# A change to a kernel

A Trainium2 kernel in raw Bass. Each change is traced through the code before it is run; then its result is given, and at the end why.

## The inputs

From the reference program:

~~~python
kernel_name = 'mk_perceiver_d1_seqx_r2_f409d2'
~~~

The reference program's inputs, by name, type and shape:

~~~text
x: float32 [32, 32, 1024]
ctx_2048: float32 [32, 257, 1024]
mask_BxS2_bk0: bool [32, 257]
L0_attn_Wq: float32 [1024, 1024]
L0_attn_Wk: float32 [1024, 1024]
L0_attn_Wv: float32 [1024, 1024]
L0_attn_Wo: float32 [1024, 1024]
L0_ffn_w_gate: float32 [4096, 1024]
L0_ffn_w_up: float32 [4096, 1024]
L0_ffn_w_down: float32 [1024, 4096]
~~~

## The kernel

This version passes the check below. Parts that the changes do not touch are left out, as marked.

~~~python
from contextlib import ExitStack
import concourse.bass as bass
from concourse import mybir
ALU = mybir.AluOpType
ACT = mybir.ActivationFunctionType
AX = mybir.AxisListType
F32 = mybir.dt.float32
F32R = mybir.dt.float32r
U8 = mybir.dt.uint8
P = 128
B, S, D, M = 32, 32, 1024, 257
MB = M // P * P
MT = MB // P
NT = B * S // P
BT = P // S
# ... lines 16 to 28 left out
RING = 3
# ... lines 30 to 43 left out
def build(nc, x_in, ctx_in, w_in, block_in, mask_in, ext_in, ext_t_in, turned_in, out):
    stack = ExitStack()
    with stack:
# ... lines 47 to 52 left out
        def sem(name):
            return stack.enter_context(nc.semaphore(name))
# ... lines 55 to 71 left out
        ctx0 = sb(a, "ctx0", [P, BT, 2, MT, HALF])
        ctx2 = sb(a, "ctx2", [P, BT, 2, MT, HALF])
        cT = [sb(a, f"cT{i}", [P, BT, 2, MB + 2]) for i in range(RING)]
        ctx1 = sb(a, "ctx1", [P, BT, 2, MT, HALF])
# ... lines 76 to 82 left out
        fill = sb(a, "fill", [P, M])
        sc_sb = sb(a, "sc_sb", [P, M])
        prob = sb(a, "prob", [P, M])
        prob_ext = sb(a, "prob_ext", [P, 1])
        neg_top = sb(a, "neg_top", [P, 1])
        total = sb(a, "total", [P, 1])
        inv = sb(a, "inv", [P, 1])
        inv_valid = sb(a, "inv_valid", [P, 1])
        a.close()
        xT_hi = [None, sb(stack, "xT_hi1", [P, KD, HALF], F32R)]
        xT_lo = [None, sb(stack, "xT_lo1", [P, KD, HALF], F32R)]
        xT_hi[0] = sb(stack, "xT_hi0", [P, KD, HALF], F32R)
        xT_lo[0] = sb(stack, "xT_lo0", [P, KD, HALF], F32R)
        raw.append(sb(stack, "raw1", [P, UNIT]))
        w_hi.append(sb(stack, "w_hi1", [P, UNIT], F32R))
        w_lo.append(sb(stack, "w_lo1", [P, UNIT], F32R))
        raw += [sb(stack, f"raw{i}", [P, UNIT]) for i in (2, 3)]
        s = ExitStack()
        qT = sb(s, "qT", [P, FT, NT * P])
        kT = sb(s, "kT", [P, FT, NT * P])
        v = sb(s, "v", [P, NT, HG * DK])
        att_pair = sb(s, "att_pair", [P, 2, 2, 2, S])
        att_p_pair = sb(s, "att_p_pair", [P, 2, HG, S])
        att_z_pair = sb(s, "att_z_pair", [P, 2, HG, P])
        att_neg_pair = sb(s, "att_neg_pair", [P, 2, HG])
        att_sum_pair = sb(s, "att_sum_pair", [P, 2, HG])
        att_inv_pair = sb(s, "att_inv_pair", [P, 2, HG])
        oT_hi_pair = [sb(s, f"oT_hi{i}", [P, 2, FT, P], F32R) for i in range(2)]
        oT_lo_pair = [sb(s, f"oT_lo{i}", [P, 2, FT, P], F32R) for i in range(2)]
        att = [att_pair[:, i] for i in range(2)]
        att_p = [att_p_pair[:, i] for i in range(2)]
        att_z = [att_z_pair[:, i] for i in range(2)]
        att_neg = [att_neg_pair[:, i] for i in range(2)]
        att_sum = [att_sum_pair[:, i] for i in range(2)]
        att_inv = [att_inv_pair[:, i] for i in range(2)]
        oT_hi = [oT_hi_pair[t // 2 % 2][:, t % 2] for t in range(NT)]
        oT_lo = [oT_lo_pair[t // 2 % 2][:, t % 2] for t in range(NT)]
        s.close()
        w_hi.append(sb(stack, "w_hi2", [P, UNIT], F32R))
        w_lo.append(sb(stack, "w_lo2", [P, UNIT], F32R))
        h_hi = sb(stack, "h_hi", [P, 2, NT * P], F32R)
        h_lo = sb(stack, "h_lo", [P, 2, NT * P], F32R)
        spare = sb(stack, "spare", [P, 3, BLK])
        K4 = 4 * HALF
        t3_hi = sb_at("t3_hi", "raw0", 0, [P, K4], F32R)
        t3_lo = sb_at("t3_lo", "raw1", 0, [P, K4], F32R)
        t2_raw = sb_at("t2_raw", "w_lo0", 0, [P, K4])
        t4_raw = sb_at("t4_raw", "w_lo1", 0, [P, K4])
        t1_raw = sb_at("t1_raw", "raw3", 0, [P, K4])
        KB = 1024
        block_at = [("raw3", 0), ("raw3", 4 * KB), ("raw2", 0), ("raw2", 4 * KB), ("w_hi2", 0), ("w_hi2", 4 * KB),
                    ("h_hi", 0)]
        b_hi = [sb_at(f"b_hi{i}", o, at, [P, BLK], F32R) for i, (o, at) in enumerate(block_at)]
        b_lo = [sb_at(f"b_lo{i}", o, at + 2 * KB, [P, BLK], F32R) for i, (o, at) in enumerate(block_at)]
        raw_at = [("spare", 0), ("spare", 2 * KB), ("spare", 4 * KB), ("xn0", 2 * KB), ("w_lo2", 0), ("w_lo2", 2 * KB)]
        blk = [sb_at(f"blk{i}", o, at, [P, BLK]) for i, (o, at) in enumerate(raw_at)]
        s_sum = sb_at("s_sum", "xn0", 0, [P, BLK])
        t_sum = sb_at("t_sum", "w_lo2", 6 * KB, [P, BLK])
        kept = [sb_at("kept0", "xn1", 0, [P, BLK]), sb_at("kept1", "xn1", 2 * KB, [P, BLK]),
                sb_at("kept2", "w_lo2", 4 * KB, [P, BLK])]
        hid = sb_at("hid", "h_lo", 0, [P, 2, NT * P])
        h_sum = [sb_at(f"h_sum{i}", "h_hi", (4 + 2 * i) * KB, [P, BLK]) for i in range(2)]
# ... lines 145 to 151 stand in the diff
        ext_added = sem("ext_added")
        mask_full = sem("mask_full")
        ext_full = [sem(f"ext_full{i}") for i in range(2)]
        ext_t_full = sem("ext_t_full")
        stored = sem("stored")
        raw_full = [sem(f"raw_full{i}") for i in range(SLOTS)]
        split_done = [sem(f"split_done{i}") for i in range(SLOTS)]
        hi_done = sem("hi_done")
        const_done = sem("const_done")
        dve_first = sem("dve_first")
        dve_own = sem("dve_own")
        next_var_ready = sem("next_var_ready")
        next_scale_ready = sem("next_scale_ready")
        next_ready = sem("next_ready")
        next_psum = sem("next_psum")
        next_act_done = sem("next_act_done")
        next_dve_done = sem("next_dve_done")
        turned_full = [sem(f"turned_full{i}") for i in range(len(LOADED))]
        c_psum = sem("c_psum")
        c_act_done = sem("c_act_done")
        c_dve_done = sem("c_dve_done")
        scores_done = sem("scores_done")
        scores_read = sem("scores_read")
        top_ready = sem("top_ready")
        exp_done = sem("exp_done")
        pt_psum = sem("pt_psum")
        pt_ready = sem("pt_ready")
        readout_done = sem("readout_done")
        readout_free = sem("readout_free")
        var_ready = sem("var_ready")
        pow_done = sem("pow_done")
        mean_scaled = sem("mean_scaled")
        scale_ready = sem("scale_ready")
        xn_ready = sem("xn_ready")
        xt_psum = sem("xt_psum")
        xt_hi_done = sem("xt_hi_done")
        xt_ready = sem("xt_ready")
        q_done = sem("q_done")
        k_done = sem("k_done")
        v_done = sem("v_done")
        q_kept = sem("q_kept")
        k_kept = sem("k_kept")
        v_kept = sem("v_kept")
        att_done = sem("att_done")
        att_read = sem("att_read")
        att_top_ready = sem("att_top_ready")
        att_exp = sem("att_exp")
        att_turned = sem("att_turned")
        z_zero = sem("z_zero")
        pv_done = sem("pv_done")
        oT_hi_done = sem("oT_hi_done")
        oT_ready = sem("oT_ready")
        wo_done = sem("wo_done")
        wo_free = sem("wo_free")
        gate_split = sem("gate_split")
        gu_done = sem("gu_done")
        silu_done = sem("silu_done")
        h_done = sem("h_done")
        h_hi_done = sem("h_hi_done")
        h_ready = sem("h_ready")
        down_done = sem("down_done")
        down_added = sem("down_added")
# ... lines 214 to 239 left out
            return 2 if c % KP == 2 else 3
        def by_pe(c):
            return (c // KP, c % KP) not in LOADED
        def turned_before(c):
            return sum(by_pe(i) for i in range(c))
        def act_before(c):
            return sum(by_act(i) for i in range(c) if by_pe(i))
        def dve_before(c):
            return turned_before(c) * BT - act_before(c)
        ROW_BANKS = (6, 6, 0, 2, 6, 2, 6, 2)
        LAST_READOUT = 0
        def next_bank(t):
            return RO if t < NT - 1 else 2
        def row_buffer(t):
            return xn[0 if t and t % 2 == 0 else 1]
        TURN_BANKS = (2, 2, 2, 2, 2, 2, 2, 6)
        TURN_AFTER = (None, 0, 1, 2, 3, 4, 5, None)
        FIRST_BANKS = ((0, 1, 2, 3), (7, 6, 5, 4))
        Q_BANKS = (5, 4, 1, 0)
        K_BANKS = (2, 3, 6, 7)
        def tile_cols(t):
            return slice(t % 2 * FT * P, (t % 2 + 1) * FT * P)
        PAIR_HEADS = slice(4 * S, 4 * S + 2 * FT * 2 * S)
        VALUE_BANKS = (5, 2, 5, 5)
        PROJECT_BANKS = (6, 2)
        def pair_heads(pair):
            return pair[:, :, :, :].rearrange("p t f (u q) -> p u (t f) q", u=2)
        pair_heads_psum = ps[:, 0:2, PAIR_HEADS].rearrange("p u (a q) -> p u a q", q=2 * S)
        WITH_SCORES = (None, None, 0, 1, 3, 4, 5, 6)
        UNIT_BANKS = (0, 2, 0, 1, 0, 3, 2)
        UNIT_STARTS = (True, True, False, True, False, True, False)
        PARTS = ((0, 0), (1, 1), (1, 0), (0, 1))
        Y = 4
        X = 0
        DOWN_BANKS = (X, Y, X, Y, X, Y, X)
        DOWN_STARTS = (True, True, False, True, False, False, False)
        ADD_TO = ((0, 0), (0, 0), (0, 1), (1, 1), (1, 1), (0, 1), (1, 0))
        ADDED_TWICE = {1: 0, 4: 3, 5: 2}
        def part_of_x(place, q):
            half, col = ADD_TO[place]
            return x[:, half * 4 + 2 * q:half * 4 + 2 * q + 2, col * HALF:(col + 1) * HALF]
        def added(c, place, q):
            return c * ADDS + (FIRST_ADDED - ADDS + 2 * place + q + 1 + (place == 6 and q == 1))
        def w_slot(n):
            return (n if n < 14 else 14 + 2 * (n - 14)) % BLOCK_SLOTS
        def h_slot(k):
            return (15 + 2 * k) % BLOCK_SLOTS
        def raw_of(unit, i):
            return (4 * unit + i) % RAW_SLOTS
        def raw_count(c, unit, i):
            return ((c - 1) * 2 + (1 + (4 * unit + i) // RAW_SLOTS)) * 16
        def hidden(tensor, part):
            i, j = part
            return tensor[:, i, j * HALF:(j + 1) * HALF]
        FIRST_HIDDEN = (0, 2, 1, 3)
        def token_tile(halves, t):
            return halves[t // 4][:, :, t % 4 * P:(t % 4 + 1) * P]
        @block.sync
        def _(sync):
            def context(t, h, b):
                return sync.dma_start(ctx[t % RING][:, b, h, :, :], ctx_in[(t * 2 + h) * BT + b])
            def tile(t):
# ... lines 302 to 308 stand in the diff
                        c = t * KP + j
                        sync.wait_ge(scores_done, c - RING + 1)
                        n = LOADED.index((t, j))
                        sync.dma_start(cT[c % RING][:, :, :, :], turned_in[n]).then_inc(turned_full[n], 16)
            def extra_rows(t):
                sync.dma_start(ext_row[t % 2][:, :], ext_in[t]).then_inc(ext_full[t % 2], 16)
            for b in range(BT):
                context(0, 0, b).then_inc(first_full[0][b], 16)
                if b == 0:
                    sync.dma_start(x[:, 0, :], x_in[:, 0, :]).then_inc(x_full[0], 16)
            for b in range(BT):
                context(0, 1, b).then_inc(first_full[1][b], 16)
            tile(1)
            extra_rows(0)
            tile(2)
            extra_rows(1)
            for t in range(RING, NT):
                sync.wait_ge(readout_done, t - RING + 1)
                sync.dma_start(x[:, t, :], x_in[:, t, :]).then_inc(x_full[t % 4], 16)
                for b in range(BT):
                    context(t, 0, b).then_inc(ctx_full[t % RING][0], 16)
                loaded(t - 1)
                for b in range(BT):
                    context(t, 1, b).then_inc(ctx_full[t % RING][1], 16)
                if t == NT - 1:
                    sync.dma_start(raw[0][:, :], w_in[0]).then_inc(raw_full[0], 16)
                sync.wait_ge(ext_added, t - RING + 1)
                extra_rows(t - 1)
            loaded(NT - 1)
            sync.wait_ge(ext_added, NT - 2)
            extra_rows(NT - 1)
            sync.wait_ge(scores_done, NT * KP)
            sync.dma_start(raw[1][:, :], w_in[1]).then_inc(raw_full[1], 16)
            sync.wait_ge(readout_done, NT)
            for i in (2, 3):
                sync.dma_start(raw[i][:, :], w_in[i]).then_inc(raw_full[i], 16)
            with sync.Fori(1, NG) as g:
                for i in range(SLOTS):
                    sync.wait_ge(split_done[i], g)
                    sync.dma_start(raw[i][:, :], w_in[g * SLOTS + i]).then_inc(raw_full[i], 16)
            for i in range(FFN_SLOTS):
                sync.wait_ge(split_done[i], ATT_USES)
                sync.dma_start(raw[i][:, :], w_in[ATT_PAIRS + i]).then_inc(raw_full[i], 16)
            def blocks(c, first, last):
                for j in range(first, last):
                    slot = j % RAW_SLOTS
                    sync.dma_start(blk[slot][:, :], block_in[(c - 1) * RAW_BLOCKS + j])\
                        .then_inc(blk_full[slot], 16)
            def second_blocks(c):
                sync.wait_ge(sum_done, (c - 1) * 12 + 3)
                blocks(c, 6, 7)
                sync.wait_ge(block_lo, (c - 1) * WB + 5)
                blocks(c, 7, 8)
                sync.wait_ge(block_lo, (c - 1) * WB + 6)
                blocks(c, 8, 9)
                sync.wait_ge(sum_done, (c - 1) * 12 + 4)
                blocks(c, 9, 10)
                sync.wait_ge(sum_done, (c - 1) * 12 + 7)
                blocks(c, 10, 11)
                sync.wait_ge(block_lo, (c - 1) * WB + 12)
                blocks(c, 11, 12)
            sync.wait_ge(wo_done, NG * NT * 2)
# ... lines 371 to 393 left out
                for i in range(4):
                    t = half * 4 + i
                    sync.wait_ge(down_added, added(NC - 1, place, i // 2) - (place == 6 and i == 2))
                    sync.dma_start(out[t * P:(t + 1) * P, cols], x[:, t, cols]).then_inc(stored, 16)
            sync.wait_ge(stored, 16 * 2 * NT)
        @block.gpsimd
        def _(pool):
            pool.memset(ident[:, :], 0.0).then_inc(const_done, 1)
            pool.memset(causal[:, :], 0.0).then_inc(const_done, 1)
            pool.memset(minus_half[:, :], -0.5).then_inc(const_done, 1)
            pool.wait_ge(const_done, 3)
            pool.affine_select(out=ident[:, :], in_=ident[:, :], compare_op=ALU.not_equal, fill=1.0,
                               base=0, pattern=[[-1, P]], channel_multiplier=1).then_inc(const_done, 1)
            for b in range(BT):
                q = slice(b * S, (b + 1) * S)
                pool.wait_ge(const_done, 4 + b)
                pool.affine_select(out=causal[q, :], in_=causal[q, :], compare_op=ALU.is_ge,
                                   fill=CAUSAL_FILL, base=0, pattern=[[-1, S]],
                                   channel_multiplier=1).then_inc(const_done, 1)
            def next_scale(t):
                pool.wait_ge(next_var_ready, t + 1)
                pool.tensor_tensor(rstd_next[:, :], var_next[:, :], minus_half[:, 0:1], ALU.pow)\
                    .then_inc(next_scale_ready, 1)
            def scales(n, t):
                count = (n - 1) * NT + t + 1
                pool.wait_ge(var_ready, count)
                pool.tensor_tensor(rstd[:, t, :], mean_var[:, t, 1:2], minus_half[:, 0:1], ALU.pow)\
                    .then_inc(pow_done, 1)
                pool.wait_ge(pow_done, count)
                pool.tensor_tensor(shift[:, t, :], mean_var[:, t, 0:1], rstd[:, t, :], ALU.mult)\
                    .then_inc(mean_scaled, 1)
                pool.wait_ge(mean_scaled, count)
                pool.tensor_scalar(shift[:, t, :], shift[:, t, :], -1.0, 1.0, ALU.mult, ALU.mult)\
                    .then_inc(scale_ready, 1)
            def weights(slot, pair, wslot):
                pool.wait_ge(hi_done, pair + 1)
                pool.tensor_tensor(w_lo[wslot][:, :], raw[slot][:, :], w_hi[wslot][:, :].bitcast(F32),
                                   ALU.subtract).then_inc(split_done[slot], 1)
            def ext_columns(t, j):
                c = t * KP + j
                if not by_pe(c):
                    return
                if c == 0:
                    pool.wait_ge(ext_t_full, 16)
                pool.wait_ge(c_psum, turned_before(c) * BT + 1)
                pool.tensor_copy(cT[c % RING][:, :, :, MB],
                                 extT[:, 2 * j:2 * j + 2, t * BT:(t + 1) * BT].rearrange("p e b -> p b e"))\
                    .then_inc(ext_column, 1)
            def first_queries(parts):
                pool.wait_ge(hi_done, 1)
                for part in parts:
                    cols = slice(part * HALF, (part + 1) * HALF)
                    ins = pool.tensor_tensor(w_lo[0][:, cols], raw[0][:, cols],
                                             w_hi[0][:, cols].bitcast(F32), ALU.subtract)
                    if part == 3:
                        ins.then_inc(split_done[0], 1)
            def add_extra(t):
                pool.wait_ge(ext_weighted, t + 1)
                for half in range(2):
                    cols = slice(half * HALF, (half + 1) * HALF)
                    ins = pool.tensor_tensor(x[:, t, cols], x[:, t, cols], ext_row[t % 2][:, cols], ALU.add)
# ... lines 455 to 464 stand in the diff
                        ext_columns(t + 1, j)
# ... lines 466 to 474 stand in the diff
                    scales(1, t)
                else:
                    first_queries(range(2, 4))
                    add_extra(t)
                    scales(1, t)
            pool.wait_ge(readout_done, NT)
            pool.wait_ge(wo_free, 2)
            pool.memset(att_z_pair[:, :, :, :], 0.0).then_inc(z_zero, 1)
            with pool.Fori(0, NG - 1) as g:
                for i in range(SLOTS):
                    weights((i + 1) % SLOTS, g * SLOTS + (i + 1), (i + 1) % 2)
            for i in range(1, SLOTS):
                weights(i, (NG - 1) * SLOTS + i, i % 2)
            def first_gate(parts):
                for part in parts:
                    cols = slice(part * HALF, (part + 1) * HALF)
                    ins = pool.tensor_tensor(w_lo[0][:, cols], raw[0][:, cols],
                                             w_hi[0][:, cols].bitcast(F32), ALU.subtract)
                    if part < 3:
                        ins.then_inc(gate_split, 1)
                    else:
                        ins.then_inc(split_done[0], 1)
            for t in range(4):
                scales(2, t)
            pool.wait_ge(hi_done, ATT_PAIRS + 1)
            first_gate(range(0, 2))
            scales(2, 4)
            first_gate(range(2, 4))
            for t in range(5, NT):
                scales(2, t)
            weights(2, ATT_PAIRS + 2, 2)
            def block_split(c, n, src):
                pool.wait_ge(block_hi, (c - 1) * WB + (n + 1))
                slot = w_slot(n)
                pool.tensor_tensor(b_lo[slot][:, :], src[:, :], b_hi[slot][:, :].bitcast(F32),
                                   ALU.subtract).then_inc(block_lo, 1)
            def hidden_split(c, k, src):
                pool.wait_ge(hid_hi, (c - 1) * HB + (k + 1))
                pool.tensor_tensor(b_lo[h_slot(k)][:, :], src, b_hi[h_slot(k)][:, :].bitcast(F32),
                                   ALU.subtract).then_inc(hid_lo_late, 1)
            def combine(dst, one, other, op):
                pool.tensor_tensor(dst[:, :], one[:, :], other[:, :], op).then_inc(sum_done, 1)
            def split_before(c, n):
                pool.wait_ge(block_lo, (c - 1) * WB + n)
            def unit(c, u):
                a11, a21, a22, a12 = [blk[raw_of(u, i)] for i in range(4)]
                for i in range(3):
                    pool.wait_ge(blk_full[raw_of(u, i)], raw_count(c, u, i))
                if u:
                    split_before(c, 7 * u)
                combine(s_sum, a21, a22, ALU.add)
                block_split(c, 7 * u, a11)
                block_split(c, 7 * u + 1, s_sum)
                split_before(c, 7 * u + 2)
                combine(s_sum, s_sum, a11, ALU.subtract)
                combine(a21, a11, a21, ALU.subtract)
                block_split(c, 7 * u + 2, s_sum)
                block_split(c, 7 * u + 3, a12)
                split_before(c, 7 * u + 3)
                combine(s_sum, a12, s_sum, ALU.subtract)
                block_split(c, 7 * u + 4, a21)
# ... lines 536 to 573 left out
        def _(act):
# ... lines 575 to 584 left out
            def context(t, j, batches=range(BT)):
                c = t * KP + j
                if not by_pe(c):
                    return
                for b in batches:
                    if b >= by_act(c):
                        continue
                    act.wait_ge(c_psum, turned_before(c) * BT + b + 1)
                    act.activation(cT[c % RING][:, b, :, 0:MB], ps[:, b, :].rearrange("p (e m) -> p e m", e=2), ACT.Copy)\
                        .then_inc(c_act_done, 1)
# ... lines 595 to 630 left out
            context(0, 2)
            context(0, 3)
            for t in range(NT - 1):
                next_turned(t + 1)
                context(t + 1, 0)
# ... lines 636 to 638 left out
                if t:
                    context(t + 1, 1)
                    probabilities(t)
                else:
                    context(1, 1, range(0, 2))
                    probabilities(0)
                    context(1, 1, range(2, 4))
                weigh_extra(t)
                context(t + 1, 2)
# ... lines 648 to 653 left out
                context(t + 1, 3)
# ... lines 655 to 866 left out
                block_high(c, 20)
                after_down(c, 3)
                hidden_high(c, 6)
                if not last:
                    block_high(c + 1, 0)
                    for place in (4, 5, 6):
                        after_down(c, place)
                        block_high(c + 1, 2 * place - 7)
                        if place < 6:
                            block_high(c + 1, 2 * place - 6)
            first_hidden(0)
            first_hidden(2)
            turned_sum_hi(1, t3_hi[:, :], raw[1][:, :])
            first_hidden(1)
            first_hidden(3)
            turned_sum_hi(2, flat(xT_hi[1][:, 0:4, :]), t1_raw[:, :])
            turned_sum_hi(3, w_hi[0][:, :], t2_raw[:, :])
            act.wait_ge(t_ready, 2)
            block_high(1, 0)
            block_high(1, 1)
            turned_sum_hi(4, w_hi[1][:, :], t4_raw[:, :])
            act.wait_ge(split_done[2], ATT_USES + 1)
            block_high(1, 2)
            block_high(1, 3)
            act.wait_ge(down_done, FIRST_ADDS)
            block_high(1, 4)
            block_high(1, 5)
            with act.Fori(1, NC - 1) as c:
                chunk(c)
            chunk(NC - 1, last=True)
        @block.tensor
        def _(pe):
            def three(dst, stat, moving, start, stop):
                pe.matmul(dst, stat[0], moving[0], start=start, stop=False)
                pe.matmul(dst, stat[0], moving[1], start=False, stop=False)
                return pe.matmul(dst, stat[1], moving[0], start=False, stop=stop)
            def turn(src, banks):
                for k in range(KD):
                    mm = pe.transpose(ps[:, banks + k // 4, (k % 4) * P:(k % 4 + 1) * P],
                                      src[:, k * P:(k + 1) * P], ident[:, :])
                return mm
            def next_turn(t):
                pe.wait_ge(next_ready, t + 1)
                if t == NT - 1:
                    pe.wait_ge(c_act_done, act_before(t * KP))
                    pe.wait_ge(c_dve_done, dve_before(t * KP))
                elif t > 1:
                    pe.wait_ge(readout_free, t - 1)
                elif t == 0:
                    pe.wait_ge(c_act_done, 4)
                turn(xn[0], next_bank(t)).then_inc(next_psum, 1)
            def first_context():
                for b in range(BT):
                    pe.wait_ge(first_full[0][b], 16)
                    for j in range(2):
                        for e in range(2):
                            at = (2 * j + e) * P
                            for m in range(MT):
                                mm = pe.transpose(ps[:, FIRST_BANKS[j][b], e * MB + m * P:e * MB + (m + 1) * P],
                                                  ctx[0][:, b, 0, m, at:at + P], ident[:, :])
                        mm.then_inc(c_psum, 1)
                    for i in range(FILLERS[b]):
# ... lines 929 to 942 stand in the diff
                        if t == NT - 1 and b == next_bank(t) + 1:
                            pe.wait_ge(next_dve_done, NT)
                        if b < by_act(before):
                            pe.wait_ge(c_act_done, act_before(before) + b + 1)
                        else:
                            pe.wait_ge(c_dve_done, dve_before(before) + b - by_act(before) + 1)
                    for e in range(2):
                        at = (2 * j + e) % 4 * P
                        for m in range(MT):
                            mm = pe.transpose(ps[:, b, e * MB + m * P:e * MB + (m + 1) * P],
                                              ctx[t % RING][:, b, j // 2, m, at:at + P], ident[:, :])
                    mm.then_inc(c_psum, 1)
            def scores_of(t, j):
                c = t * KP + j
                if by_pe(c):
                    pe.wait_ge(c_act_done, act_before(max(c + 1, 2)))
                    pe.wait_ge(c_dve_done, dve_before(max(c + 1, 2)))
                    pe.wait_ge(ext_column, turned_before(c + 1))
                else:
                    pe.wait_ge(turned_full[LOADED.index((t, j))], 16)
                if j == 0:
                    pe.wait_ge(next_act_done, t + 1)
                    pe.wait_ge(next_dve_done, t + 1)
                    if t:
                        pe.wait_ge(scores_read, t)
                for e in range(2):
                    k = 2 * j + e
                    for b in range(BT):
                        q = slice(b * S, (b + 1) * S)
                        mm = pe.matmul(ps[q, SC, 0:M], xt[:, k, q], cT[c % RING][:, b, e, 0:M],
                                       start=(k == 0), stop=(k == KD - 1))
                mm.then_inc(scores_done, 1)
            def probabilities(t):
                pe.wait_ge(exp_done, t + 1)
                for m in range(MT):
                    mm = pe.transpose(ps[:, PT, m * P:(m + 1) * P], prob[:, m * P:(m + 1) * P], ident[:, :])
                mm.then_inc(pt_psum, 1)
            def readout(t):
                pe.wait_ge(pt_ready, t + 1)
                if t < NT - 1:
                    pe.wait_ge(next_act_done, t + 2)
                    pe.wait_ge(next_dve_done, t + 2)
                    if t == NT - 2:
                        pe.wait_ge(readout_free, t)
                        pe.wait_ge(xt_ready, 1)
                else:
                    pe.wait_ge(xt_ready, 3)
                bank = RO if t < NT - 1 else LAST_READOUT
                for h in range(2):
                    for m in range(MT):
                        for b in range(BT):
                            q = slice(b * S, (b + 1) * S)
                            mm = pe.matmul(ps[q, bank + h, :], pT[:, m, q], ctx[t % RING][:, b, h, m, :],
                                           start=(m == 0), stop=(m == MT - 1), skip_group_check=True)
                mm.then_inc(readout_done, 1)
            def turn_rows(t):
                pe.wait_ge(xn_ready, t + 1)
                if t < 2:
                    pe.wait_ge(readout_free, 6 + t)
                elif t < 4:
                    pe.wait_ge(c_act_done, act_before(NT * KP))
                    pe.wait_ge(c_dve_done, dve_before(NT * KP))
# ... lines 1005 to 1012 left out
            context(0, 2, range(0, 2))
            scores_of(0, 0)
            context(0, 2, range(2, 3))
            scores_of(0, 1)
            context(0, 2, range(3, 4))
            context(0, 3)
            scores_of(0, 2)
            scores_of(0, 3)
            for t in range(NT - 1):
                next_turn(t + 1)
                context(t + 1, 0)
                if t:
                    context(t + 1, 1)
                    probabilities(t)
                    context(t + 1, 2)
                else:
                    context(1, 1, range(0, 2))
                    probabilities(0)
                    context(1, 1, range(2, 4))
                readout(t)
                if t == 0:
                    context(1, 2)
                scores_of(t + 1, 0)
                scores_of(t + 1, 1)
                context(t + 1, 3)
# ... lines 1038 to 1061 left out
            def scores(g, st):
                for h in range(HG):
                    r = slice((h % 2) * DK, (h % 2 + 1) * DK)
                    at = st % 2 * 2 * S + h // 2 * S
                    for b in range(BT):
# ... lines 1067 to 1354 left out
        def _(dve):
# ... lines 1356 to 1388 left out
            def context(t, j):
                c = t * KP + j
                if not by_pe(c):
                    return
                for b in range(by_act(c), BT):
                    dve.wait_ge(c_psum, turned_before(c) * BT + b + 1)
                    dve.tensor_copy(cT[c % RING][:, b, :, 0:MB], ps[:, b, :].rearrange("p (e m) -> p e m", e=2))\
                        .then_inc(c_dve_done, 1)
            def fills(t):
                if t < 2:
                    dve.wait_ge(mask_full, 16 * (t + 1))
                dve.tensor_reduce(valid[:, t, :], mask[:, t, :], AX.X, ALU.max)
                noted(dve.tensor_scalar(fill[:, :], mask[:, t, :], BIG, -BIG, ALU.mult, ALU.add))
            def softmax(t):
                dve.wait_ge(scores_done, (t + 1) * KP)
                noted_wait()
                dve.scalar_tensor_tensor(out=sc_sb[:, :], in0=ps[:, SC, 0:M], scalar=D ** -0.5,
                                         in1=mask[:, t, :], op0=ALU.mult, op1=ALU.mult)\
                    .then_inc(scores_read, 1)
                dve.wait_ge(scores_read, t + 1)
                noted(dve.tensor_tensor(sc_sb[:, :], sc_sb[:, :], fill[:, :], ALU.add))
                noted_wait()
                dve.tensor_reduce(neg_top[:, :], sc_sb[:, :], AX.X, ALU.max, negate=True)\
                    .then_inc(top_ready, 1)
            def sums(t):
                dve.wait_ge(exp_done, t + 1)
                noted(dve.reciprocal(inv[:, :], total[:, :]))
                noted_wait()
                noted(dve.tensor_scalar(inv_valid[:, :], inv[:, :], valid[:, t, :], None, ALU.mult))
                noted_wait()
                dve.tensor_tensor(prob_ext[:, :], prob[:, MB:M], inv_valid[:, :], ALU.mult)\
                    .then_inc(inv_ready, 1)
            def add_readout(t):
                dve.wait_ge(readout_done, t + 1)
                dve.wait_ge(inv_ready, t + 1)
                dve.wait_ge(ext_added, t + 1)
                bank = RO if t < NT - 1 else LAST_READOUT
                for half in range(2):
                    part = x[:, t, half * HALF:(half + 1) * HALF]
                    ins = dve.scalar_tensor_tensor(out=part, in0=ps[:, bank + half, :],
                                                   scalar=inv_valid[:, 0:1], in1=part, op0=ALU.mult,
                                                   op1=ALU.add)
                ins.then_inc(readout_free, 1)
            def row_stats(t):
                dve.wait_ge(readout_free, t + 1)
                noted(both_stats(stats, t))
                noted_wait()
                noted(dve.bn_aggr(mean_var[:, t, :], stats[:, :, :]))
                noted_wait()
                dve.tensor_scalar(mean_var[:, t, 1:2], mean_var[:, t, 1:2], EPS, None, ALU.add)\
                    .then_inc(var_ready, 1)
            def row_lo(t):
                dve.wait_ge(xt_hi_done, t + 1)
                dve.tensor_tensor(token_tile(xT_lo, t), tile_psum(ps, ROW_BANKS[t]),
                                  token_tile(xT_hi, t).bitcast(F32), ALU.subtract).then_inc(xt_ready, 1)
            next_stats(0)
            next_normalise(0)
            first_context(3)
            next_turned(0)
            context(0, 2)
            next_stats(1)
            context(0, 3)
            next_normalise(1)
            fills(0)
            for t in range(NT - 1):
                softmax(t)
                next_turned(t + 1)
                context(t + 1, 0)
                sums(t)
# ... lines 1458 to 1473 stand in the diff
                    row_lo(0)
                if t == 6:
                    row_lo(1)
            softmax(NT - 1)
            row_lo(2)
            sums(NT - 1)
            row_lo(3)
            add_readout(NT - 1)
            row_lo(4)
            row_stats(NT - 1)
            row_lo(5)
            row_lo(6)
            row_lo(7)
            own = [0, 0]
            class at:
                base = 0
            def mark(ins):
                own[0] += 1
                ins.then_inc(dve_own, 1)
            def settle():
                dve.wait_ge(dve_own, at.base + own[0])
            def tile_stats(t):
                mark(both_stats(stats, t))
                settle()
                mark(dve.bn_aggr(mean_var[:, t, :], stats[:, :, :]))
                settle()
                dve.tensor_scalar(mean_var[:, t, 1:2], mean_var[:, t, 1:2], EPS, None, ALU.add)\
                    .then_inc(var_ready, 1)
            def turned_lo(n, t):
                dve.wait_ge(xt_hi_done, NT + t + 1)
                dve.tensor_tensor(token_tile(xT_lo, t), tile_psum(ps, TURN_BANKS[t]),
                                  token_tile(xT_hi, t).bitcast(F32), ALU.subtract).then_inc(xt_ready, 1)
            dve.memset(att_inv[0][:, :], 0.0).then_inc(wo_free, 2)
            def add_projected(g, t, bank=6):
                dve.wait_ge(wo_done, g * 16 + 2 * (t + 1))
                part = x[:, t, :].rearrange("p (e n) -> p e n", e=2)
                dve.tensor_tensor(part, ps[:, bank:bank + 2, :], part, ALU.add).then_inc(wo_free, 2)
            def group(g, last=False):
                for j in range(2 * FT):
                    dve.wait_ge(k_done, g * 4 + (j + 1))
                    dve.tensor_copy(kT[:, j % 2, (j // 2) * HALF:(j // 2 + 1) * HALF], ps[:, K_BANKS[j], :])\
                        .then_inc(k_kept, 1)
                def masked(st):
                    two = st % 2
                    at = two * 2 * S
                    src = ps[:, 0:2, at:at + 2 * S].rearrange("p e (h k) -> p e h k", h=2)
                    return dve.tensor_tensor(att_pair[:, two, :, :, :], src,
                                             causal[:, :].unsqueeze(1).unsqueeze(1).broadcast_to([P, 2, 2, S]),
                                             ALU.add)
                def mask_scores(st):
                    two = st % 2
                    dve.wait_ge(att_done, g * 8 + (st + 1))
                    masked(st).then_inc(att_read, 1)
                    dve.wait_ge(att_read, g * 8 + (st + 1))
                    dve.tensor_reduce(att_neg[two][:, :],
                                      flat3(att[two]).rearrange("p (h k) -> p h k", h=HG), AX.X,
                                      ALU.max, negate=True).then_inc(att_top_ready, 1)
                def turn_probabilities(st):
                    two = st % 2
                    dve.wait_ge(att_exp, g * 8 + (st + 1))
                    mark(dve.reciprocal(att_inv[two][:, :], att_sum[two][:, :]))
# ... lines 1535 to 1539 left out
                    for b in range(BT):
# ... lines 1541 to 1557 left out
                def turn_pair(i):
# ... lines 1559 to 1567 left out
                    for b in range(BT):
# ... lines 1569 to 1628 left out
            dve.wait_ge(const_done, 4 + BT)
# ... lines 1630 to 1787 left out
def kernel(x, ctx_2048, mask_BxS2_bk0, L0_attn_Wq, L0_attn_Wk, L0_attn_Wv, L0_attn_Wo,
# ... lines 1789 to 1793 left out
    halves = ctx[:, :MB].reshape(NT, BT, MT, P, 2, HALF).transpose(0, 4, 1, 3, 2, 5)\
        .reshape(NT * 2 * BT, P, MT, HALF)
    def turned(t, j):
        part = ctx[t * BT:(t + 1) * BT, :, j * 2 * P:(j + 1) * 2 * P].reshape(BT, M, 2, P).transpose(3, 0, 2, 1)
# ... lines 1798 to 1841 left out
~~~

## The check

Each version is built for the chip and then run in the instruction-level simulator with its race detector on. The run must end, and the outputs must be finite and agree with the reference within bounds. A version can fail by a data race, a semaphore race, a deadlock, NaN or inf, wrong values, a read of memory that it has not written, or a refusal by the build. The simulator fills memory that was never written with NaN and refuses most reads of bytes that still belong to an earlier tile.

## Change 1, to the kernel above

~~~diff
--- before.py
+++ after.py
@@ -145,7 +145,7 @@
         ps = stack.enter_context(nc.psum_tensor("ps", [P, 8, HALF], F32))
         x_full = [sem(f"x_full{i}") for i in range(4)]
         ctx_full = [[sem(f"ctx_full{i}_{h}") for h in range(2)] for i in range(RING)]
-        first_full = [[sem(f"first_full{h}_{b}") for b in range(BT)] for h in range(2)]
+        first_full = [[sem(f"first_full{h}_{b}") for b in range(BT)] for h in range(3)]
         ext_column = sem("ext_column")
         inv_ready = sem("inv_ready")
         ext_weighted = sem("ext_weighted")
@@ -302,7 +302,8 @@
                 sync.dma_start(x[:, t, :], x_in[:, t, :]).then_inc(x_full[t % 4], 16)
                 for h in range(2):
                     for b in range(BT):
-                        context(t, h, b).then_inc(ctx_full[t % RING][h], 16)
+                        full = first_full[2][b] if t == 1 and h == 0 else ctx_full[t % RING][h]
+                        context(t, h, b).then_inc(full, 16)
             def loaded(t):
                 for j in range(KP):
                     if (t, j) in LOADED:
@@ -455,10 +456,9 @@
                 ins.then_inc(ext_added, 1)
             pool.wait_ge(const_done, 4 + BT)
             next_scale(0)
-            for j in range(3):
+            for j in range(4):
                 ext_columns(0, j)
             next_scale(1)
-            ext_columns(0, 3)
             for t in range(NT):
                 if t + 1 < NT:
                     for j in range(2):
@@ -466,9 +466,12 @@
                     add_extra(t)
                     ext_columns(t + 1, 2)
                 if t + 2 < NT:
+                    if t == 1:
+                        scales(1, 0)
                     next_scale(t + 2)
                     ext_columns(t + 1, 3)
-                    scales(1, t)
+                    if t:
+                        scales(1, t)
                 elif t + 1 < NT:
                     first_queries(range(0, 2))
                     ext_columns(t + 1, 3)
@@ -929,14 +932,16 @@
                         pe.transpose(ps[:, SC, 0:P], ident[:, :], ident[:, :])
             def context(t, j, batches=range(BT)):
                 c = t * KP + j
-                if t and j % 2 == 0:
-                    pe.wait_ge(ctx_full[t % RING][j // 2], (t // RING + (t % RING > 0)) * BT * 16)
+                by_batch = t == 0 or t == 1 and j < 2
+                if not by_batch and j % 2 == 0:
+                    others = t % RING == 2 or t % RING == 1 and j // 2 == 1
+                    pe.wait_ge(ctx_full[t % RING][j // 2], (t // RING + others) * BT * 16)
                 if not by_pe(c):
                     return
                 before = max((i for i in range(c) if by_pe(i)), default=None)
                 for b in batches:
-                    if t == 0 and j % 2 == 0:
-                        pe.wait_ge(first_full[j // 2][b], 16)
+                    if by_batch and j % 2 == 0:
+                        pe.wait_ge(first_full[2 * t + j // 2][b], 16)
                     if before is not None:
                         if t == NT - 1 and b == next_bank(t):
                             pe.wait_ge(next_act_done, NT)
@@ -1458,16 +1463,18 @@
                 context(t + 1, 1)
                 if t:
                     context(t + 1, 2)
+                    if t == 1:
+                        row_stats(0)
                     if t + 2 < NT:
                         next_stats(t + 2)
                         next_normalise(t + 2)
                     add_readout(t)
+                    row_stats(t)
                 else:
                     next_stats(2)
+                    context(1, 2)
                     add_readout(0)
-                    context(1, 2)
                     next_normalise(2)
-                row_stats(t)
                 context(t + 1, 3)
                 fills(t + 1)
                 if t == 5:
~~~

### Trace

1. The diff, hunk by hunk.
 - `first_full` grows from 2 to 3 rows of `BT` = 4 semaphores (P // S = 128 // 32), so four more.
 - `tile(t)` on the sync queue: tile 1, half 0 now increments `first_full[2][b]` instead of `ctx_full[1][0]`.
 - Pool prologue: `ext_columns(0, 3)` now precedes `next_scale(1)`.
 - Pool loop: `scales(1, 0)` moves from trip t=0 to trip t=1, ahead of `next_scale(3)`.
 - PE `context`: new wait conditions and counts for tile 1 half 0 and for `ctx_full[1][0]`.
 - DVE loop: `row_stats(0)` moves from trip 0 to trip 1 after `context(2, 2)`; `context(1, 2)` moves ahead of `add_readout(0)`.

2. Semaphore budget. The printed list from `x_full` to `down_added` comes to roughly 100, even with a generous guess for `SLOTS` and `LOADED`; some names sit in left-out lines. The Trainium skill's overview gives 256 per NeuronCore. Four more fit comfortably.

3. Counts on slot 1, half 0. `ctx_full[1][0]` is now incremented only by tiles 4 and 7, four DMAs of 16 each: 64, then 128. The PE waits:
 - t=4, j=0: `others` is 4%3==2 false, or 4%3==1 and 0==1 false, so (1+0)*64 = 64. Matches.
 - t=7, j=0: (2+0)*64 = 128. Matches.
 - t=1, j=2: `by_batch` false, `others` true, (0+1)*64 = 64 on `ctx_full[1][1]`. Matches tile 1's half 1. t=4 gives 128, t=7 gives 192; both match.

4. The other slots. Slot 0: tile 0 uses `first_full`, so t=3 waits 64 and t=6 waits 128 on both halves. Slot 2: t=2 waits 64, t=5 waits 128. Both equal the increments so far. Each wait demands the complete sum of all issued DMAs on that semaphore. Could tile 7's pieces fill tile 4's wait early? Sync waits `readout_done` >= 5 before tile 7, and readout 4 follows the PE waits on tile 4 in PE order. Closed.

5. Batch waits. At t=0, j=0 the index is 0 and at j=2 it is 1, as before. At t=1, j=0 it is 2*1+0 = 2, inside the three rows. `context(1, 1)` has j odd and takes no batch wait on a DMA itself; all four batches of `context(1, 0)` were waited for earlier on the PE, and both read half 0 (j//2 = 0). `readout(1)` also reads both halves of `ctx[1]`; half 1 is covered by the t=1, j=2 wait of 64.

6. The new batch wait stands after `if not by_pe(c): return`. If (1, 0) were in `LOADED`, the wait would vanish. `LOADED` itself is left out, but the sync queue calls `loaded(t - 1)` only for t from RING = 3, plus `loaded(NT - 1)`, so a turned block is fetched only for tiles 2 to 7. The PE's `turned_full` wait for a tile 1 entry could never be met in the passing kernel, so (1, 0) is not there. The wait is issued.

7. Reuse of `ctx[1]`: tile 4's DMA waits `readout_done` >= 2, after every read of tile 1. Unchanged by the new semaphore name.

8. Pool prologue. `ext_columns(0, 3)` waits `c_psum` >= 3*4+1 = 13. It writes column MB of `cT[0]`, which `scores_of(0, 0)` reads. The 13th `c_psum` increment is on `context(0, 3)`, issued on the PE after `scores_of(0, 0)` and `scores_of(0, 1)`. The tensor engine page says matmuls start and complete in program order, so that read is finished. No overwrite race.

9. Can the delayed `next_scale(1)` form a cycle? Pool needs `context(0, 3)`'s first batch on the PE. That needs `ext_column` 1 and 2 (Pool already did them), the first c=2 copy by ACT, and tile 0's `next_*_done`. DVE runs `context(0, 2)`, `next_stats(1)`, `context(0, 3)` and only then `next_normalise(1)`, the natural consumer of the second scale. ACT runs `context(0, 2)`, `context(0, 3)` before `next_turned(1)`. None of the printed steps needs `next_scale_ready` = 2 before `context(0, 3)`. No cycle.

10. DVE trip 0 now: softmax(0), next_turned(1), context(1,0), sums(0), context(1,1), next_stats(2), context(1,2), add_readout(0), next_normalise(2), context(1,3), fills(1). Does PE `context(1, 2)` need `readout_free`? PE issues `readout(0)`, then `context(1, 2)`; readout(0) waits `pt_ready` 1 and tile 1's `next_*_done` = 2, and `context(1, 2)` waits only the c=5 copies. `next_turn(2)` wants `readout_free` >= 1, given by add_readout(0) in trip 0. Pool `add_extra(0)` needs `ext_weighted`, which ACT issues before its `context(1, 2)`. Closed. PSUM banks: context uses 0 to 3, readout uses `RO` and the next bank, and the PE order of these two is untouched.

11. `inv_valid` is read by add_readout(0) and rewritten by sums(1). The removed `readout_free` wait of row_stats(0) used to sit between. Is the write still ordered? sums(1) does `noted(reciprocal)` then `noted_wait()` before writing `inv_valid`; the PSUM page calls the VectorE queue strict FIFO, and that reciprocal is behind add_readout(0). The wait, taken as covering the noted reciprocal, stands after the old read. Ordered.

12. Row 0's own data. `row_stats(0)` still waits `readout_free` >= 1 before reading `x[:, 0, :]`. No DMA rewrites row 0; later x loads go to rows 3 to 7. `stats` is written with its aggregation settled by `noted_wait` before the next use in `row_stats(1)`. Totals: row_stats runs for 0 and 1 in trip 1, 2 to 6 in their trips, 7 at the end, in order, so `var_ready` counts 1 to 8 still name the right rows.

13. Pool and DVE in trip 1. Pool: ext(2,0), ext(2,1), add_extra(1), ext(2,2), scales(1,0), next_scale(3), ext(2,3), scales(1,1). DVE: context(2,2), row_stats(0) giving `var_ready` = 1, next_stats(3), next_normalise(3), add_readout(1), row_stats(1) giving 2, context(2,3). scales(1,0) meets count 1 before DVE needs `next_scale_ready` = 4; scales(1,1) meets 2 after. `add_extra(1)` does not wait on DVE's add_readout. Tile 3's x waits `readout_done` >= 1, already met. No cycle.

14. Middle and last trips: t=3 gives next_scale(5), ext(4,3), scales(1,3) as before; t=6 and t=7 take the unchanged branches. `if t: scales(1, t)` covers 1 to 5 and the later branches 6 and 7. No row is lost or repeated.

15. Who consumes `scale_ready` = 1? The ACT lines 636 to 653 are left out. If ACT needed row 0's scale during trip 0, it would stop before the tile 2 copies that Pool's `ext_columns(2, ...)` depends on. The printed uses point later: `turn_rows(0)` waits `readout_free` >= 6, DVE's `row_lo(0)` falls in the late trips, and rows 0 and 1 share `xn[1]`. An early need is not shown.

16. Weighing. Every new count matches its increments and each moved statement keeps a wait. The riskiest new access is the PE read of tile 1 half 0, closed by `pe.wait_ge(first_full[2 * t + j // 2][b], 16)`; the remaining doubt is the unseen ACT consumer of row 0's scale. The forecast is that it passes.

Verdict before the run: it passes the check (chance of passing: 88 in 100).

### Result

The version passed the check. It also gave the right result on a Trainium2 chip.

## Why change 1 passed

A near version failed with a semaphore race:

~~~text
SemaphoreRace: SP (I-95) increments semaphore 110:first_full0_0 from 16 to 32 and is not ordered after PE (I-1697)'s wait for it >= 16, which can be met by SP (I-85) (incremented it to 16) and also by this update: on hardware the wait may pass after either.
~~~

From that version to this one:

~~~diff
--- before.py
+++ after.py
@@ -146,5 +146,5 @@
         x_full = [sem(f"x_full{i}") for i in range(4)]
         ctx_full = [[sem(f"ctx_full{i}_{h}") for h in range(2)] for i in range(RING)]
-        first_full = [[sem(f"first_full{h}_{b}") for b in range(BT)] for h in range(2)]
+        first_full = [[sem(f"first_full{h}_{b}") for b in range(BT)] for h in range(3)]
         ext_column = sem("ext_column")
         inv_ready = sem("inv_ready")
@@ -303,5 +303,5 @@
                 for h in range(2):
                     for b in range(BT):
-                        full = first_full[0][b] if t == 1 and h == 0 else ctx_full[t % RING][h]
+                        full = first_full[2][b] if t == 1 and h == 0 else ctx_full[t % RING][h]
                         context(t, h, b).then_inc(full, 16)
             def loaded(t):
@@ -942,5 +942,5 @@
                 for b in batches:
                     if by_batch and j % 2 == 0:
-                        pe.wait_ge(first_full[j // 2][b], (t + 1) * 16)
+                        pe.wait_ge(first_full[2 * t + j // 2][b], 16)
                     if before is not None:
                         if t == NT - 1 and b == next_bank(t):
~~~

The easiest place to break was the per-batch arrival of tile 1, half 0. SP issues its four DMAs in `tile(1)` with no wait after tile 0's, so both sets can be in flight.

The near version put both on `first_full[0][b]`. The message names the result: I-95 raises `first_full0_0` from 16 to 32, unordered after PE's wait for 16, which I-85 is meant to meet. The Trainium skill's DMA page gives the chip's side: a DMA's sixteen increments land separately, so two DMAs in flight can together fill a wait before the first has landed.

Here tile 1 has `first_full[2][b]`, and `pe.wait_ge(first_full[2 * t + j // 2][b], 16)` picks row 2 for t=1, j=0. Each semaphore of the three rows takes exactly one DMA. The deciding rule comes from the message, backed by that page.

`ctx_full[1][0]` now starts at tile 4, so its waits are 64 and 128. Tile 7's increments follow `readout_done` >= 5, which follows the wait for 64.

The moved `row_stats(0)` and `scales(1, 0)` stay in row order: `var_ready` reaches 1 before `next_stats(3)` and `next_normalise(3)`, and Pool takes `scales(1, 0)` before `next_scale(3)`.

The trace in hindsight. The forecast was right. Steps 3 to 5 decided it, with correct counts and one row per tile half, though step 5 checks only the row's index and does not ask what sharing row 0 would do. Step 10 is false in "waits only the c=5 copies": at t=1, j=2 `by_batch` is false, so PE also waits `ctx_full[1][1]` >= 64, as step 3 had found; no cycle follows. Step 15 is false in "lines 636 to 653 are left out": `context(t + 1, 1)`, `probabilities(t)`, `weigh_extra(t)` and `context(t + 1, 2)` are printed between the gaps. Step 11 assumed the body of `noted_wait`, step 9 part of ACT's prologue, and step 15 the consumer of `scale_ready`. The pass settles those doubts in the simulator; the chip run gave the right result.

To carry over. When a DMA's completion moves to another semaphore, check whether another DMA on that semaphore is ordered neither after the first one's wait nor after the first one's increments; if so, and that wait asks for less than the complete sum of both, give each its own semaphore (or wait for that sum), then recount every later wait on the semaphore it left.
